# A change to a kernel

A Trainium2 kernel in raw Bass. Each change is traced through the code before it is run; then its result is given, and at the end why.

## The inputs

From the reference program:

~~~python
kernel_name = 'mk_adj_resnorm_d2_adj_r2_3f2e95'
~~~

The reference program's inputs, by name, type and shape:

~~~text
x: float32 [64, 128, 384]
adj: float32 [64, 128, 128]
L0_gnn_Wl: float32 [2, 384, 384]
L0_gnn_bl: float32 [2, 384]
L0_gnn_Ws: float32 [2, 384, 384]
L0_gnn_bs: float32 [2, 384]
L0_gnn_Wr: float32 [2, 384, 384]
L0_gnn_br: float32 [2, 384]
L0_gnn_ln_w: float32 [2, 384]
L0_gnn_ln_b: float32 [2, 384]
L1_gnn_wq: float32 [384, 384]
L1_gnn_bq: float32 [384]
L1_gnn_wk: float32 [384, 384]
L1_gnn_bk: float32 [384]
L1_gnn_wv: float32 [384, 384]
L1_gnn_bv: float32 [384]
L1_gnn_wo: float32 [384, 384]
L1_gnn_bo: float32 [384]
L1_gnn_w1: float32 [384, 1536]
L1_gnn_b1: float32 [1536]
L1_gnn_w2: float32 [1536, 384]
L1_gnn_b2: float32 [384]
L1_gnn_alpha1: float32 [384]
L1_gnn_gamma1: float32 [384]
L1_gnn_alpha2: float32 [384]
L1_gnn_gamma2: float32 [384]
~~~

## The kernel

This version passes the check below. Parts that the changes do not touch are left out, as marked.

~~~python
from contextlib import ExitStack
import concourse.bass as bass
from concourse import mybir
ALU = mybir.AluOpType
ACT = mybir.ActivationFunctionType
AX = mybir.AxisListType
F32 = mybir.dt.float32
F32R = mybir.dt.float32r
def phase_graph_conv(nc, ident, exponent, x_ring, x1_out, s_free, s_x1_in, x, adj, w_gcn, rows_gcn, x1, w_attn, w_split, n_batch, S, D, H):
    KC = D // 128
    N_LAYER = 2
    LN_EPS_GCN = 1e-12
# ... lines 13 to 15 left out
    RING = 4
    L, R, SELF = 0, 1, 2
    GAIN, SHIFT = 3, 4
    with ExitStack() as ctx:
        def sb(name, shape, dt=F32):
            return ctx.enter_context(nc.sbuf_tensor(name, shape, dt))
        def sem(name):
            return ctx.enter_context(nc.semaphore(name))
# ... lines 24 to 27 left out
        rows = [sb(f"a_rows{l}", [128, 5, D]) for l in range(N_LAYER)]
        x_in = x_ring
        adj_in = [sb(f"a_adj_in{s}", [128, S]) for s in range(RING)]
# ... lines 31 to 41 left out
        attn = sb("a_attn", [128, 2, S])
# ... lines 43 to 76 left out
        s_whi = sem("s_whi")
        s_wlo = [[sem(f"s_wlo{l}{m}") for m in range(3)] for l in range(N_LAYER)]
        s_in = [sem(f"s_in{s}") for s in range(RING)]
        s_t = sem("s_t")
# ... lines 81 to 112 left out
        s_o = sem("s_o")
        s_y = sem("s_y")
# ... lines 115 to 127 left out
        def wait(eng, s, value):
            if not isinstance(value, int) or value > 0:
                eng.wait_ge(s, value)
        def steps(eng, half):
            for t in range(RING):
                half(0, t, 0)
                if t > 0:
                    half(0, t, 1)
            with eng.Fori(0, n_batch // RING - 2) as i:
                for off in range(RING, 2 * RING):
                    half(i, off, 0)
                    half(i, off, 1)
            for t in range(n_batch - RING, n_batch):
                half(t // RING, t % RING, 0)
                half(t // RING, t % RING, 1)
            half(n_batch // RING, n_batch % RING, 1)
        def buffers_free(n):
            return 1 if isinstance(n, int) and n == 1 else n - 1
        def three_passes(eng, out, a, b, start, stop):
            a_hi, a_lo = a
            b_hi, b_lo = b
            eng.matmul(out, a_hi, b_hi, start=start, stop=False)
            eng.matmul(out, a_hi, b_lo, start=False, stop=False)
            return eng.matmul(out, a_lo, b_hi, start=False, stop=stop)
        def flat(ap):
            return ap.rearrange("p a b -> p (a b)")
# ... lines 154 to 175 left out
        with nc.Block() as block:
# ... lines 177 to 496 left out
            def _(pe):
# ... lines 498 to 511 left out
                def half(i, off, layer):
# ... lines 513 to 553 left out
                    for a in range(2):
                        mm = pe.transpose(p_aT[:, a * 128:(a + 1) * 128], attn[:, a, :], ident[:, :])
                    mm.then_inc(s_aT, 1)
# ... lines 557 to 560 left out
                    if first:
# ... lines 562 to 565 left out
                    pe.wait_ge(s_hr_lo, q + 1)
                    pe.wait_ge(s_aT_lo, q + 1)
                    wait(pe, s_ctx_s, q - 1)
                    three_passes(pe, p_ctx[par][:, 0:D], (aT_hi[:, 0, :], aT_lo[:, 0, :]), (hl_hi[:, :], hl_lo[:, :]),
                                 True, False)
# ... lines 571 to 577 stand in the diff
    NCH = H * HP // 128
    GB = 4
    NT = GB * S
    RMS_EPS = 1e-6
    SCALE = float(DH) ** -0.5
    XR = 4
    PERIOD = 2 * GB
    with ExitStack() as ctx:
        def sb(name, shape, dt=F32):
            return ctx.enter_context(nc.sbuf_tensor(name, shape, dt))
        def sem(name):
            return ctx.enter_context(nc.semaphore(name))
        (wq_hi, wq_lo), (wk_hi, wk_lo), (wv_hi, wv_lo), (wo_hi, wo_lo) = w_split
        w1_hi, w1_lo = w1_split
        b_qk = sb("b_b_qk", [128, 2, NCH])
        rows = sb("b_rows", [128, 4, D])
        w1_raw = [sb(f"b_w1_raw{s}", [128, NT]) for s in range(2)]
        x_in = x_ring
        x_res = [sb(f"b_x_res{s}", [128, D]) for s in range(2)]
        x_bo = [sb(f"b_x_bo{s}", [128, D]) for s in range(2)]
        adj_in = [sb(f"b_adj_in{p}", [128, GB, S]) for p in range(2)]
        xT_hi = [sb(f"b_xT_hi{p}", [128, KC, NT], F32R) for p in range(2)]
        xT_lo = [sb(f"b_xT_lo{p}", [128, KC, NT], F32R) for p in range(2)]
        q_sb, k_sb = ([sb(f"b_{a}{p}", [128, NT]) for p in range(2)] for a in "qk")
        v_sb = [sb(f"b_v{p}", [128, GB, D]) for p in range(2)]
        prob = [sb(f"b_prob{p}", [128, 2, GB, S]) for p in range(2)]
        neg_max = [sb(f"b_neg_max{p}", [128, 2 * GB]) for p in range(2)]
        row_sum = [sb(f"b_row_sum{p}", [128, 2, GB]) for p in range(2)]
        r_sum = [sb(f"b_r_sum{p}", [128, 2, GB]) for p in range(2)]
        pT_sb = sb("b_pT_sb", [128, 2 * GB, S])
        context = [sb(f"b_context{p}", [128, GB, D]) for p in range(2)]
        cT_hi = sb("b_cT_hi", [128, KC * 128], F32R)
        cT_lo = sb("b_cT_lo", [128, KC * 128], F32R)
        y = [sb(f"b_y{s}", [128, D]) for s in range(2)]
        square = sb("b_square", [128, D])
        sum_sq = [sb(f"b_sum_sq{s}", [128, 1]) for s in range(2)]
# ... lines 614 to 620 stand in the diff
        p_pT = ctx.enter_context(nc.psum_tensor("b_p_pT", [128, 2 * GB, S], F32))
        p_c = ctx.enter_context(nc.psum_tensor("b_p_c", [128, 512], F32))
        p_m = ctx.enter_context(nc.psum_tensor("b_p_m", [128, 512], F32))
        s_const = sem("b_s_const")
        s_small = sem("b_s_small")
        s_wload = [sem(f"b_s_wload{s}") for s in range(2)]
        s_whi, s_wlo = sem("b_s_whi"), sem("b_s_wlo")
        s_x = s_x1_in
        s_xr = [sem(f"b_s_xr{s}") for s in range(2)]
        s_adj = [sem(f"b_s_adj{p}") for p in range(2)]
        s_t, s_t_hi, s_t_lo = sem("b_s_t"), sem("b_s_t_hi"), sem("b_s_t_lo")
        s_q, s_q_sb = sem("b_s_q"), sem("b_s_q_sb")
        s_k, s_k_sb = sem("b_s_k"), sem("b_s_k_sb")
        s_v, s_v_sb = sem("b_s_v"), sem("b_s_v_sb")
        s_sc = sem("b_s_sc")
        s_logit = sem("b_s_logit")
        s_max = sem("b_s_max")
        s_exp = sem("b_s_exp")
        s_rsum = sem("b_s_rsum")
        s_pT, s_pT_sb = sem("b_s_pT"), sem("b_s_pT_sb")
        s_c = sem("b_s_c")
        s_cn = sem("b_s_cn")
        s_cT, s_cT_hi, s_cT_lo = sem("b_s_cT"), sem("b_s_cT_hi"), sem("b_s_cT_lo")
        s_o = sem("b_s_o")
# ... lines 645 to 651 stand in the diff
                self.static = isinstance(i, int)
                self.no = i * PERIOD + off
                self.exists = not self.static or 0 <= self.no < n_batch
                self.sub = off % GB
                self.par = (off // GB) % 2
                self.odd = off % 2
            def plus(self, d):
                return Item(self.i, self.off + d)
            def over(self, m):
                return self.i * (PERIOD // m) + self.off // m
        def wait(eng, s, value):
            if not isinstance(value, int) or value > 0:
                eng.wait_ge(s, value)
        def flat(ap):
            return ap.rearrange("p a b -> p (a b)")
        def t_bank(j):
            if j.static and j.no < 5:
# ... lines 669 to 681 stand in the diff
            b_hi, b_lo = b
            eng.matmul(out, a_hi, b_hi, start=start, stop=False)
            eng.matmul(out, a_hi, b_lo, start=False, stop=False)
            return eng.matmul(out, a_lo, b_hi, start=False, stop=stop)
        COLS = w1.shape[2] // NT
        N_PIECE = KC * COLS
        def w1_piece(j):
            k, c = divmod(j, COLS)
            c = slice(c * NT, (c + 1) * NT)
            return w1[k][:, c], w1_hi[:, k, c], w1_lo[:, k, c]
        def piece_at(n):
            j = n.no - (n_batch - PERIOD) if n.static else -1
            return j if 0 <= j < N_PIECE else None
# ... lines 695 to 707 stand in the diff
                    j = n.plus(7)
                    if j.exists and not (j.static and j.no < XR):
                        wait(sp, s_t, j.no - XR + 1)
                        sp.dma_start(x_in[j.off % XR][:, :], x1[j.no]).then_inc(s_x[j.off % XR], 16)
                    j = n.plus(5)
                    if j.exists and not (j.static and j.no < GB):
                        wait(sp, s_logit, j.no * 2 - 2 * (GB + j.sub))
                        sp.dma_start(adj_in[j.par][:, j.sub, :], adj[j.no]).then_inc(s_adj[j.par], 16)
                    j = n.plus(-4)
                    if j.exists:
                        wait(sp, s_xbo, j.no - 1)
                        sp.dma_start(x_res[j.odd][:, :], x1[j.no]).then_inc(s_xr[j.odd], 16)
                    j = n.plus(-7)
# ... lines 721 to 726 stand in the diff
                            wait(sp, s_wlo, j - 1)
# ... lines 728 to 736 stand in the diff
                pool.wait_ge(s_small, 16 * 5)
                def step(n):
                    j = n.plus(-5)
                    if j.exists:
                        pool.wait_ge(s_xr[j.odd], j.over(2) * 16 + 16)
                        wait(pool, s_y, j.no - 1)
                        pool.tensor_tensor(x_bo[j.odd][:, :], x_res[j.odd][:, :], rows[:, 0, :],
                                           ALU.add).then_inc(s_xbo, 1)
                    j = n.plus(-6)
                    if j.exists:
                        pool.wait_ge(s_ms, j.no + 1)
                        pool.tensor_tensor(r_rms[:, :], mean_sq[:, :], exponent[:, :], ALU.pow).then_inc(s_rms, 1)
# ... lines 749 to 755 stand in the diff
                    act.wait_ge(s_max, n.no * 2 + (h + 1))
                    if h == 0:
                        wait(act, s_rsum, n.no - 1)
                    for b in range(GB):
                        e = act.activation(prob[n.odd][:, h, b, :], prob[n.odd][:, h, b, :], ACT.Exp,
# ... lines 761 to 766 stand in the diff
                        act.wait_ge(s_t, j.no + 1)
                        act.activation(xT_hi[j.par][:, :, j.sub * S:(j.sub + 1) * S],
                                       t_bank(j)[:, 0:D].rearrange("p (k n) -> p k n", k=KC), ACT.Copy).then_inc(s_t_hi, 1)
                    j = n.plus(-1)
                    if j.exists:
                        act.wait_ge(s_pT, j.no + 1)
                        act.activation(flat(pT_sb[:, :, :]), flat(p_pT[:, :, :]), ACT.Copy).then_inc(s_pT_sb, 1)
# ... lines 774 to 776 left out
                    if j.exists:
                        act.wait_ge(s_cT, j.no + 1)
                        act.activation(cT_hi[:, :], p_m[:, 0:D], ACT.Copy).then_inc(s_cT_hi, 1)
                    j = n.plus(1)
                    if j.exists:
                        if j.static and j.no == 0:
                            act.wait_ge(s_small, 16 * 5)
                        act.wait_ge(s_q, j.no + 1)
                        act.activation(q_sb[j.odd][:, :], p_q[:, :], ACT.Identity,
                                       bias=b_qk[:, 0, j.sub:j.sub + 1]).then_inc(s_q_sb, 1)
                    if n.exists:
                        exps(n, 1).then_inc(s_exp, 1)
                    j = n.plus(1)
                    if j.exists:
                        act.wait_ge(s_k, j.no + 1)
                        act.activation(k_sb[j.odd][:, :], p_k[:, :], ACT.Identity,
# ... lines 793 to 809 stand in the diff
                        if j.static and j.no == 0:
                            dve.wait_ge(s_small, 16 * 5)
                        dve.wait_ge(s_v, j.no + 1)
                        dve.tensor_tensor(v_sb[j.par][:, j.sub, :], p_m[:, 0:D], rows[:, 3, :], ALU.add).then_inc(s_v_sb, 1)
                    if n.exists:
                        dve.wait_ge(s_adj[n.par], n.over(PERIOD) * (16 * GB) + 16 * GB)
                        wait(dve, s_pT, n.no - 1)
                        for h in range(2):
                            dve.wait_ge(s_sc, n.no * 2 + (h + 1))
                            dve.scalar_tensor_tensor(out=flat(prob[n.odd][:, h, :, :]), in0=flat(p_s[:, h, :, :]), scalar=SCALE,
                                                     in1=flat(adj_in[n.par][:, :, :]), op0=ALU.mult, op1=ALU.add)\
                               .then_inc(s_logit, 1)
                            dve.wait_ge(s_logit, n.no * 2 + (h + 1))
                            dve.tensor_reduce(neg_max[n.odd][:, h * GB:(h + 1) * GB], prob[n.odd][:, h, :, :], AX.X, ALU.max,
                                              negate=True).then_inc(s_max, 1)
                    j = n.plus(5)
                    if j.exists:
                        dve.wait_ge(s_t_hi, j.no + 1)
                        c = slice(j.sub * S, (j.sub + 1) * S)
                        dve.tensor_tensor(xT_lo[j.par][:, :, c], t_bank(j)[:, 0:D].rearrange("p (k n) -> p k n", k=KC),
                                          xT_hi[j.par][:, :, c].bitcast(F32), ALU.subtract).then_inc(s_t_lo, 1)
                    j = n.plus(-1)
                    if j.exists:
                        dve.wait_ge(s_exp, j.no + 1)
# ... lines 834 to 871 stand in the diff
                    c = slice(j.sub * 128, (j.sub + 1) * 128)
                    for k in range(KC):
                        mm = three_passes(pe, out[:, :], (hi[:, k, c], lo[:, k, c]),
                                          (xT_hi[j.par][:, k, :], xT_lo[j.par][:, k, :]), k == 0, k == KC - 1)
                    return mm
                def step(n):
                    if n.exists:
                        pe.wait_ge(s_q_sb, n.no + 1)
                        pe.wait_ge(s_k_sb, n.no + 1)
                        wait(pe, s_logit, n.no * 2)
                        for h in range(2):
                            r = slice(h * HP, h * HP + DH)
                            for b in range(GB):
                                c = slice(b * S, (b + 1) * S)
                                mm = pe.matmul(p_s[:, h, b, :], q_sb[n.odd][r, c], k_sb[n.odd][r, c], start=True, stop=True)
                            if h == 0:
                                mm.then_inc(s_sc, 1)
                        mm.then_inc(s_sc, 1)
                    j = n.plus(5)
                    if j.exists:
# ... lines 892 to 896 left out
                        for k in range(KC):
                            mm = pe.transpose(t_bank(j)[:, k * 128:(k + 1) * 128], x_in[j.off % XR][:, k * 128:(k + 1) * 128],
# ... lines 899 to 901 left out
                    if j.exists:
                        pe.wait_ge(s_exp, j.no + 1)
                        wait(pe, s_pT_sb, j.no)
                        for h in range(2):
                            for b in range(GB):
                                mm = pe.transpose(p_pT[:, h * GB + b, :], prob[j.odd][:, h, b, :], ident[:, :])
# ... lines 908 to 914 left out
                    if j.exists:
# ... lines 916 to 921 left out
                        for k in range(KC):
                            mm = pe.transpose(p_m[:, k * 128:(k + 1) * 128],
# ... lines 924 to 930 left out
                    if j.exists:
                        pe.wait_ge(s_cT_lo, j.no + 1)
                        for k in range(KC):
                            c = slice(k * 128, (k + 1) * 128)
                            mm = three_passes(pe, p_m[:, 0:D], (cT_hi[:, c], cT_lo[:, c]),
# ... lines 936 to 938 left out
                    if j.exists:
                        pe.wait_ge(s_pT_sb, j.no + 1)
                        pe.wait_ge(s_v_sb, j.no - j.sub + GB)
                        wait(pe, s_cn, j.no)
                        for h in range(2):
                            head = 2 * j.sub + h
                            d = slice(head * DH, (head + 1) * DH)
                            for b in range(GB):
                                i = h * GB + b
                                mm = pe.matmul(p_c[:, i * DH:(i + 1) * DH], pT_sb[:, i, :], v_sb[j.par][:, b, d],
                                               start=True, stop=True)
                        mm.then_inc(s_c, 1)
                    j = n.plus(3)
                    if j.exists:
                        pe.wait_ge(s_t_lo, j.no + 1)
                        if n.plus(-5).exists:
                            pe.wait_ge(s_y, n.plus(-5).no + 1)
                        elif n.plus(5).static and n.plus(5).no < 5:
                            wait(pe, s_v_sb, j.no)
                        elif n.plus(5).exists:
                            pe.wait_ge(s_t_lo, n.plus(5).no + 1)
                        for k in range(KC):
                            c = slice(j.sub * S, (j.sub + 1) * S)
                            mm = three_passes(pe, p_m[:, 0:D], (xT_hi[j.par][:, k, c], xT_lo[j.par][:, k, c]),
# ... lines 963 to 969 stand in the diff
    NG = n_batch // GB
    NT = GB * S
    RMS_EPS = 1e-6
    LN_EPS = 1e-5
    T_STEP = {2: 0, 4: 1, 6: 2, 8: 3}
    with ExitStack() as ctx:
        def sb(name, shape, dt=F32):
            return ctx.enter_context(nc.sbuf_tensor(name, shape, dt))
        def sem(name):
            return ctx.enter_context(nc.semaphore(name))
        w1_hi, w1_lo = w1_split
# ... lines 981 to 984 left out
        rows = sb("c_rows", [128, 3, D])
        x2_in = [sb(f"c_x2_in{p}", [128, GB, D]) for p in range(2)]
        x1_in = [sb(f"c_x1_in{p}", [128, GB, D]) for p in range(2)]
        xT_hi = [sb(f"c_xT_hi{p}", [128, KC, NT], F32R) for p in range(2)]
        xT_lo = [sb(f"c_xT_lo{p}", [128, KC, NT], F32R) for p in range(2)]
# ... lines 990 to 993 left out
        square = sb("c_square", [128, D])
        sum_sq = [sb(f"c_sum_sq{b}", [128, 1]) for b in range(GB)]
        mean_sq = [sb(f"c_mean_sq{b}", [128, 1]) for b in range(GB)]
        r_rms = [sb(f"c_r_rms{b}", [128, 1]) for b in range(GB)]
# ... lines 998 to 1004 left out
        def bank(name):
            return ctx.enter_context(nc.psum_tensor(name, [128, 512], F32))
# ... lines 1007 to 1009 left out
        s_small = sem("c_s_small")
        s_wload = [sem(f"c_s_wload{k}") for k in range(KC)]
        s_whi = sem("c_s_whi")
        s_wlo = sem("c_s_wlo")
        s_wlo_pool = sem("c_s_wlo_pool")
        s_x2 = [sem(f"c_s_x2_{p}") for p in range(2)]
        s_x1 = [sem(f"c_s_x1_{p}") for p in range(2)]
        s_t = sem("c_s_t")
# ... lines 1018 to 1027 left out
        s_y = sem("c_s_y")
        s_sq = sem("c_s_sq")
        s_ms = sem("c_s_ms")
        s_rms = sem("c_s_rms")
        s_z = sem("c_s_z")
# ... lines 1033 to 1037 left out
        s_o = sem("c_s_o")
        s_store = [sem(f"c_s_store{b}") for b in range(GB)]
        def wait(eng, s, value):
            if not isinstance(value, int) or value > 0:
                eng.wait_ge(s, value)
# ... lines 1043 to 1048 left out
        def is_last(i, p):
            return isinstance(i, int) and 2 * i + p == NG - 1
        def is_first(i, p):
            return isinstance(i, int) and 2 * i + p == 0
        def all_groups(eng, group):
            for p in range(2):
                group(0, p)
            with eng.Fori(1, NG // 2 - 1) as i:
# ... lines 1057 to 1060 left out
        x1_v = x1.rearrange("(g b) s d -> g s b d", b=GB)
        x2_v = x2.rearrange("(g b) s d -> g s b d", b=GB)
        W_PARTS = [tuple(half[:, k * (FC // KC):(k + 1) * (FC // KC), :].rearrange("p c n -> p (c n)")
                         for half in (w2_hi, w2_lo)) for k in range(KC)]
        def t_bank(b, first):
            return p_f2[b] if first else p_T
# ... lines 1067 to 1077 stand in the diff
                        wait(sp, s_y, batches(i, p, 0))
                        wait(sp, s_xb, batches(i, p, 0))
                        sp.dma_start(x2_in[1 - p][:, :, :], x2_v[groups(i, p) + 1]).then_inc(s_x2[1 - p], 16)
                        wait(sp, s_sum, batches(i, p, 0))
                        sp.dma_start(x1_in[1 - p][:, :, :], x1_v[groups(i, p) + 1]).then_inc(s_x1[1 - p], 16)
                    if not is_first(i, p):
                        for b in range(GB):
                            n = i * (2 * GB) + (p * GB + b - GB)
                            sp.wait_ge(s_o, n + 1)
                            sp.dma_start(out[n], o_out[b][:, :]).then_inc(s_store[b], 16)
                all_groups(sp, group)
                for b in range(GB):
                    n = n_batch - GB + b
                    sp.wait_ge(s_o, n + 1)
                    sp.dma_start(out[n], o_out[b][:, :]).then_inc(s_store[b], 16)
                for b in range(GB):
                    sp.wait_ge(s_store[b], 16 * NG)
            @block.gpsimd
            def _(pool):
                for k in range(1, KC):
                    hi, lo = W_PARTS[k]
                    pool.wait_ge(s_whi, k + 1)
# ... lines 1100 to 1118 left out
                def group(i, p):
                    if not is_first(i, p):
                        finals(i, p)
                    for b in range(GB):
                        pool.wait_ge(s_x2[p], i * 16 + 16)
                        pool.wait_ge(s_t, batches(i, p, b) + 1)
                        pool.tensor_tensor(x2_in[p][:, b, :], x2_in[p][:, b, :], rows[:, 0, :], ALU.add).then_inc(s_xb, 1)
                    for b in range(GB):
                        pool.wait_ge(s_x1[p], i * 16 + 16)
                        pool.tensor_tensor(x1_in[p][:, b, :], x1_in[p][:, b, :], rows[:, 2, :], ALU.add).then_inc(s_xg, 1)
# ... lines 1129 to 1131 left out
            def _(act):
                def transposed_hi(i, p, b, first=False):
                    act.wait_ge(s_t, batches(i, p, b) + 1)
                    act.activation(xT_hi[p % 2][:, :, b * S:(b + 1) * S],
                                   t_bank(b, first)[:, 0:D].rearrange("p (k n) -> p k n", k=KC),
# ... lines 1137 to 1143 stand in the diff
                weights_hi(0)
                def silu(n, par, f):
                    act.wait_ge(s_f1, n + 1)
                    wait(act, s_hid_lo, n)
                    act.activation(hid[:, :], p_f1[par][:, :], ACT.Silu, bias=b1_col[:, f:f + 1]).then_inc(s_silu, 1)
                def squares(i, p):
                    for b in range(GB):
                        n = batches(i, p, b)
                        act.wait_ge(s_y, n + 1)
                        wait(act, s_sq, n)
                        act.activation(square[:, :], y[b][:, :], ACT.Square,
# ... lines 1155 to 1160 stand in the diff
                    for f in range(FC):
                        if not (is_last(i, p) and f == FC - 1):
                            silu(chunks(i, p, f) + 1, (f + 1) % 2, (f + 1) % FC)
                        if f in T_STEP and not is_last(i, p):
                            transposed_hi(i, p + 1, T_STEP[f])
                        if f == 0 and not is_first(i, p):
                            squares(i, p - 1)
                all_groups(act, group)
                squares(NG // 2, -1)
            @block.vector
            def _(dve):
                def transposed_lo(i, p, b, first=False):
                    dve.wait_ge(s_t_hi, batches(i, p, b) + 1)
                    dve.tensor_tensor(xT_lo[p % 2][:, :, b * S:(b + 1) * S],
                                      t_bank(b, first)[:, 0:D].rearrange("p (k n) -> p k n", k=KC),
                                      xT_hi[p % 2][:, :, b * S:(b + 1) * S].bitcast(F32), ALU.subtract).then_inc(s_t_lo, 1)
                for b in range(GB):
                    transposed_lo(0, 0, b, True)
# ... lines 1179 to 1185 stand in the diff
                    dve.tensor_copy(hid_hi[par][:, :], hid[:, :]).then_inc(s_hid_hi, 1)
                    dve.wait_ge(s_hid_hi, n + 1)
                    dve.tensor_tensor(hid_lo[par][:, :], hid[:, :], hid_hi[par][:, :].bitcast(F32),
                                      ALU.subtract).then_inc(s_hid_lo, 1)
                def sums(i, p):
                    for b in range(GB):
# ... lines 1192 to 1195 left out
                        else:
                            dve.wait_ge(s_hid_used, chunks(i, p, FC))
                        dve.tensor_tensor(y[b][:, :], p_f2[b][:, 0:D], x2_in[p][:, b, :], ALU.add).then_inc(s_y, 1)
                def mean_square(n, b):
                    dve.wait_ge(s_sq, n + 1)
# ... lines 1201 to 1206 stand in the diff
                def statistics(n, b):
                    dve.wait_ge(s_sum, n + 1)
                    dve.bn_stats(stats[:, :], z[b][:, :]).then_inc(s_stats, 1)
                    dve.wait_ge(s_stats, n + 1)
# ... lines 1211 to 1213 left out
                    dve.tensor_scalar(var_eps[b][:, :], mv[b][:, 1:2], LN_EPS, None, ALU.add).then_inc(s_var, 1)
                def normalise(n, b, stores):
                    dve.wait_ge(s_rstd, n + 1)
                    wait(dve, s_store[b], stores)
                    dve.tensor_scalar(o_out[b][:, :], z[b][:, :], mv[b][:, 0:1], rstd[b][:, 0:1],
                                      ALU.subtract, ALU.mult).then_inc(s_o, 1)
                def finals(i, p, f):
                    for piece, lag in ((mean_square, 1), (scale_rms, 2), (statistics, 4)):
# ... lines 1222 to 1234 left out
                            finals(i, p, f)
                    sums(i, p)
                all_groups(dve, group)
                for f in range(FC):
                    finals(NG // 2, 0, f)
# ... lines 1240 to 1251 stand in the diff
                    c = slice(f * 128, (f + 1) * 128)
                    for k in range(KC):
                        pe.matmul(p_f1[par][:, :], w1_hi[:, k, c], xT_hi[p][:, k, :], start=(k == 0), stop=False)
                        pe.matmul(p_f1[par][:, :], w1_hi[:, k, c], xT_lo[p][:, k, :], start=False, stop=False)
                        mm = pe.matmul(p_f1[par][:, :], w1_lo[:, k, c], xT_hi[p][:, k, :], start=False, stop=(k == KC - 1))
                    mm.then_inc(s_f1, 1)
                def out_product(i, p, f):
                    n = chunks(i, p, f)
                    par = f % 2
                    pe.wait_ge(s_hid_lo, n + 1)
                    if is_first(i, p) and f % (FC // KC) == 0:
                        part = f // (FC // KC)
                        pe.wait_ge(s_wlo if part == 0 else s_wlo_pool, max(part, 1))
                    for b in range(GB):
                        if f == 0:
                            wait(pe, s_y, batches(i, p, b) - (GB - 1))
                        c = slice(b * S, (b + 1) * S)
                        pe.matmul(p_f2[b][:, 0:D], hid_hi[par][:, c], w2_hi[:, f, :], start=(f == 0), stop=False)
                        pe.matmul(p_f2[b][:, 0:D], hid_hi[par][:, c], w2_lo[:, f, :], start=False, stop=False)
                        mm = pe.matmul(p_f2[b][:, 0:D], hid_lo[par][:, c], w2_hi[:, f, :], start=False, stop=(f == FC - 1))
                        if b == GB - 1:
                            mm.then_inc(s_hid_used, 1)
# ... lines 1274 to 1291 left out
def make_constants(nc, ident, exponent):
    with nc.semaphore("k_s_const") as s_const, nc.Block() as block:
        @block.gpsimd
        def _(pool):
            pool.memset(ident[:, :], 0.0).then_inc(s_const, 1)
            pool.memset(exponent[:, :], -0.5)
            pool.wait_ge(s_const, 1)
            pool.affine_select(out=ident[:, :], in_=ident[:, :], compare_op=ALU.not_equal, fill=1.0,
                               base=0, pattern=[[-1, 128]], channel_multiplier=1)
def graph_stack_kernel(nc, x, adj, w_gcn, rows_gcn, w_attn, bqk, rows_at, w1, b1, w2, rows_ff, out):
    n_batch, S, D = x.shape
    F = b1.shape[0] * b1.shape[1]
    H = 2 * bqk.shape[3]
    KC = D // 128
    HP = 64
    x1 = nc.dram_tensor("x1_scratch", (n_batch, S, D), F32, kind="Internal").ap()
    x2 = nc.dram_tensor("x2_scratch", (n_batch, S, D), F32, kind="Internal").ap()
    with ExitStack() as ctx:
        def parts(name, cols, to):
            return [to.enter_context(nc.sbuf_tensor(f"{name}_{part}", [128, KC, cols], F32R)) for part in ("hi", "lo")]
        ident = ctx.enter_context(nc.sbuf_tensor("k_ident", [128, 128], F32))
        exponent = ctx.enter_context(nc.sbuf_tensor("k_exponent", [128, 1], F32))
# ... lines 1314 to 1330 stand in the diff
    P, D, F, H, L = 128, 384, 1536, 8, 2
    KC, FC = D // P, F // P
    a = {n: _np.asarray(v) for n, v in t.items()}
    def every_partition(*rows):
        stacked = _np.stack(rows)
        return _np.broadcast_to(stacked, (P, *stacked.shape))
    w = _np.stack([a['L0_gnn_Wl'], a['L0_gnn_Wr'], a['L0_gnn_Ws']], 1)
    w_gcn = w.transpose(0, 1, 3, 2).reshape(L, 3, KC, P, D).transpose(0, 1, 3, 2, 4).reshape(L, 3, P, KC * D)
    rows_gcn = _np.stack([a['L0_gnn_bl'], a['L0_gnn_br'], a['L0_gnn_bs'], a['L0_gnn_ln_w'], a['L0_gnn_ln_b']], 1)
    return {
        'x': a['x'],
        'adj': a['adj'],
        'w_gcn': w_gcn,
        'rows_gcn': _np.broadcast_to(rows_gcn[:, None], (L, P, 5, D)),
        'w_attn': _np.stack([a[f'L1_gnn_w{m}'] for m in 'qkvo']).reshape(4, KC, P, D).transpose(0, 2, 1, 3).reshape(4, P, KC * D),
        'bqk': _np.stack([a['L1_gnn_bq'], a['L1_gnn_bk']]).reshape(2, H // 2, 2, D // H).transpose(0, 2, 3, 1),
# ... lines 1347 to 1370 left out
~~~

## The check

Each version is built for the chip and then run in the instruction-level simulator with its race detector on. The run must end, and the outputs must be finite and agree with the reference within bounds. A version can fail by a data race, a semaphore race, a deadlock, NaN or inf, wrong values, a read of memory that it has not written, or a refusal by the build. The simulator fills memory that was never written with NaN and refuses most reads of bytes that still belong to an earlier tile. The race detector takes semaphore waits and drains, with what follows from them, as order. Queue order serves between TensorE's matmuls and transposes, except in the row-tile case below; on another engine it does not order a compute instruction's write after an earlier compute instruction's read, whatever the distance. It also counts as data races, when nothing orders them, two engines on one PSUM bank and 32-partition quadrant, reads included; two matmuls from different row tiles of one tiling mode into one bank and quadrant; and two Pool instructions in which different Q7 cores both read or both write the same 16 partitions, the cores being counted from each operand's start partition. A wait on an engine's compute instruction covers its earlier compute instructions. Most reads of SBUF or PSUM bytes last written under another tensor's name are refused, padding included.

## Change 1, to the kernel above

~~~diff
--- before.py
+++ after.py
@@ -571,7 +571,7 @@
                     three_passes(pe, p_ctx[par][:, 0:D], (aT_hi[:, 1, :], aT_lo[:, 1, :]), (hr_hi[:, :], hr_lo[:, :]),
                                  False, True).then_inc(s_ctx, 1)
                 steps(pe, half)
-def phase_attention(nc, ident, exponent, x_ring, s_x1_in, x1_stores, x1, adj, w_split, bqk, rows_at, x2, w1, w1_split, n_batch, S, D, H):
+def phase_attention(nc, ident, exponent, x_ring, x2_out, s_x1_in, x1_stores, s_x2_in, s_store, x1, adj, w_split, bqk, rows_at, x2, w1, w1_split, n_batch, S, D, H):
     KC = D // 128
     DH = D // H
     HP = 64
@@ -614,7 +614,6 @@
         mean_sq = sb("b_mean_sq", [128, 1])
         r_rms = sb("b_r_rms", [128, 1])
         z = sb("b_z", [128, D])
-        x2_out = [sb(f"b_x2_out{s}", [128, D]) for s in range(2)]
         p_q = ctx.enter_context(nc.psum_tensor("b_p_q", [128, NT], F32))
         p_k = ctx.enter_context(nc.psum_tensor("b_p_k", [128, NT], F32))
         p_s = ctx.enter_context(nc.psum_tensor("b_p_s", [128, 2, GB, S], F32))
@@ -645,7 +644,6 @@
         s_xbo = sem("b_s_xbo")
         s_y, s_sq, s_ms, s_rms = sem("b_s_y"), sem("b_s_sq"), sem("b_s_ms"), sem("b_s_rms")
         s_z, s_x2 = sem("b_s_z"), sem("b_s_x2")
-        s_store = [sem(f"b_s_store{s}") for s in range(2)]
         class Item:
             def __init__(self, i, off):
                 self.i, self.off = i, off
@@ -669,13 +667,18 @@
                 return (p_c, flat(p_pT[:, 0:GB, :]), flat(p_pT[:, GB:2 * GB, :]), flat(p_s[:, 0, :, :]), p_c)[j.no]
             return p_m
         LEAD, TAIL = 5, 7
-        def steps(eng, step):
+        last_group = [n_batch - GB + b for b in range(GB)]
+        cT_banks = (p_m, p_q, p_k, flat(p_s[:, 0, :, :]))
+        o_banks = (flat(p_s[:, 1, :, :]), flat(p_pT[:, 0:GB, :]), flat(p_pT[:, GB:2 * GB, :]), p_c)
+        cT_par = n_batch // GB % 2
+        last_cT = [(xT_hi[cT_par][:, :, b * S:(b + 1) * S], xT_lo[cT_par][:, :, b * S:(b + 1) * S]) for b in range(GB)]
+        def steps(eng, step, tail=1):
             for n in range(-LEAD, PERIOD):
                 step(Item(0, n))
             with eng.Fori(1, n_batch // PERIOD - 1) as i:
                 for off in range(PERIOD):
                     step(Item(i, off))
-            for n in range(n_batch - PERIOD, n_batch + TAIL):
+            for n in range(n_batch - PERIOD, n_batch + tail):
                 step(Item(0, n))
         def three_passes(eng, out, a, b, start, stop):
             a_hi, a_lo = a
@@ -695,13 +698,13 @@
         with nc.Block() as block:
             @block.sync
             def _(sp):
-                for b in range(GB):
-                    sp.dma_start(adj_in[0][:, b, :], adj[b]).then_inc(s_adj[0], 16)
+                sp.dma_start(rows[:, :, :], rows_at).then_inc(s_small, 16)
                 sp.wait_ge(s_const, 1)
                 for a in range(2):
                     for h in range(2):
                         sp.dma_start(b_qk[h * HP:h * HP + DH, a, :], bqk[a, h]).then_inc(s_small, 16)
-                sp.dma_start(rows[:, :, :], rows_at).then_inc(s_small, 16)
+                for b in range(GB):
+                    sp.dma_start(adj_in[0][:, b, :], adj[b]).then_inc(s_adj[0], 16)
                 for s, value in x1_stores:
                     sp.wait_ge(s, value)
                 def step(n):
@@ -721,6 +724,10 @@
                     if j.exists:
                         sp.wait_ge(s_x2, j.no + 1)
                         sp.dma_start(x2[j.no], x2_out[j.odd][:, :]).then_inc(s_store[j.odd], 16)
+                    if n.static and 0 <= n.no - n_batch < XR:
+                        sp.wait_ge(s_store[n.odd], 16)
+                        sp.wait_ge(s_t, n_batch)
+                        sp.dma_start(x_in[n.no % XR][:, :], x2[n.no % XR]).then_inc(s_x2_in, 16)
                     pieces = (0, 1) if piece_at(n) == 0 else (piece_at(n.plus(1)),)
                     for j in pieces:
                         if j is not None:
@@ -728,9 +735,7 @@
                             sp.dma_start(w1_raw[j % 2][:, :], w1_piece(j)[0]).then_inc(s_wload[j % 2], 16)
                 for m in range(-7, -LEAD):
                     step(Item(0, m))
-                steps(sp, step)
-                for s in range(2):
-                    sp.wait_ge(s_store[s], 16 * (n_batch // 2))
+                steps(sp, step, TAIL)
             @block.gpsimd
             def _(pool):
                 pool.memset(b_qk[:, :, :], 0.0).then_inc(s_const, 1)
@@ -749,7 +754,7 @@
                         pool.wait_ge(s_z, j.no + 1)
                         wait(pool, s_store[j.odd], j.over(2) * 16)
                         pool.tensor_tensor(x2_out[j.odd][:, :], z[:, :], rows[:, 2, :], ALU.add).then_inc(s_x2, 1)
-                steps(pool, step)
+                steps(pool, step, TAIL)
             @block.scalar
             def _(act):
                 def exps(n, h):
@@ -761,6 +766,11 @@
                                            bias=neg_max[n.odd][:, h * GB + b:h * GB + b + 1],
                                            accum_out=row_sum[n.odd][:, h, b:b + 1])
                     return e
+                def squares(j):
+                    act.wait_ge(s_y, j.no + 1)
+                    wait(act, s_sq, j.no)
+                    act.activation(square[:, :], y[j.odd][:, :], ACT.Square,
+                                   accum_out=sum_sq[j.odd][:, 0:1]).then_inc(s_sq, 1)
                 def step(n):
                     j = n.plus(5)
                     if j.exists:
@@ -793,17 +803,47 @@
                                        bias=b_qk[:, 1, j.sub:j.sub + 1]).then_inc(s_k_sb, 1)
                     j = n.plus(-5)
                     if j.exists:
-                        act.wait_ge(s_y, j.no + 1)
-                        wait(act, s_sq, j.no)
-                        act.activation(square[:, :], y[j.odd][:, :], ACT.Square,
-                                       accum_out=sum_sq[j.odd][:, 0:1]).then_inc(s_sq, 1)
+                        squares(j)
                     j = piece_at(n)
                     if j is not None:
                         act.wait_ge(s_wload[j % 2], 16 * (j // 2 + 1))
                         act.activation(w1_piece(j)[1], w1_raw[j % 2][:, :], ACT.Copy).then_inc(s_whi, 1)
                 steps(act, step)
+                for b, j in enumerate(last_group):
+                    act.wait_ge(s_cT, j + 1)
+                    act.activation(last_cT[b][0], cT_banks[b][:, 0:D].rearrange("p (k n) -> p k n", k=KC),
+                                   ACT.Copy).then_inc(s_cT_hi, 1)
+                for j in last_group:
+                    squares(Item(0, j))
             @block.vector
             def _(dve):
+                def divide_context(j):
+                    dve.wait_ge(s_c, j.no + 1)
+                    wait(dve, s_rsum, j.no + 1)
+                    for h in range(2):
+                        head = 2 * j.sub + h
+                        c = dve.tensor_tensor(context[j.par][:, :, head * DH:(head + 1) * DH],
+                                              p_c[:, h * GB * DH:(h + 1) * GB * DH].rearrange("p (b d) -> p b d", b=GB),
+                                              r_sum[j.odd][:, h, :].unsqueeze(2).broadcast_to([128, GB, DH]), ALU.mult)
+                    c.then_inc(s_cn, 1)
+                def mean_square(j):
+                    dve.wait_ge(s_sq, j.no + 1)
+                    dve.tensor_scalar(mean_sq[:, :], sum_sq[j.odd][:, :], 1.0 / D, RMS_EPS,
+                                      ALU.mult, ALU.add).then_inc(s_ms, 1)
+                def scale_rms(j):
+                    dve.wait_ge(s_rms, j.no + 1)
+                    wait(dve, s_x2, j.no)
+                    dve.scalar_tensor_tensor(out=z[:, :], in0=y[j.odd][:, :], scalar=r_rms[:, 0:1], in1=rows[:, 1, :],
+                                             op0=ALU.mult, op1=ALU.mult).then_inc(s_z, 1)
+                def residual_sum(j, product):
+                    dve.wait_ge(s_xbo, j.no + 1)
+                    wait(dve, s_z, j.no - 1)
+                    dve.wait_ge(s_o, j.no + 1)
+                    dve.tensor_tensor(y[j.odd][:, :], product[:, 0:D], x_bo[j.odd][:, :], ALU.add).then_inc(s_y, 1)
+                def w1_low(j):
+                    dve.wait_ge(s_whi, j + 1)
+                    _, hi, lo = w1_piece(j)
+                    dve.tensor_tensor(lo, w1_raw[j % 2][:, :], hi.bitcast(F32), ALU.subtract).then_inc(s_wlo, 1)
                 def step(n):
                     j = n.plus(2)
                     if j.exists:
@@ -834,38 +874,39 @@
                         dve.reciprocal(flat(r_sum[j.odd][:, :, :]), flat(row_sum[j.odd][:, :, :])).then_inc(s_rsum, 1)
                     j = n.plus(-2)
                     if j.exists:
-                        dve.wait_ge(s_c, j.no + 1)
-                        wait(dve, s_rsum, j.no + 1)
-                        for h in range(2):
-                            head = 2 * j.sub + h
-                            c = dve.tensor_tensor(context[j.par][:, :, head * DH:(head + 1) * DH],
-                                                  p_c[:, h * GB * DH:(h + 1) * GB * DH].rearrange("p (b d) -> p b d", b=GB),
-                                                  r_sum[j.odd][:, h, :].unsqueeze(2).broadcast_to([128, GB, DH]), ALU.mult)
-                        c.then_inc(s_cn, 1)
+                        divide_context(j)
                     j = n.plus(-5)
                     if j.exists:
                         dve.wait_ge(s_cT_hi, j.no + 1)
                         dve.tensor_tensor(cT_lo[:, :], p_m[:, 0:D], cT_hi[:, :].bitcast(F32), ALU.subtract).then_inc(s_cT_lo, 1)
                     j = n.plus(-6)
                     if j.exists:
-                        dve.wait_ge(s_sq, j.no + 1)
-                        dve.tensor_scalar(mean_sq[:, :], sum_sq[j.odd][:, :], 1.0 / D, RMS_EPS,
-                                          ALU.mult, ALU.add).then_inc(s_ms, 1)
-                        dve.wait_ge(s_rms, j.no + 1)
-                        wait(dve, s_x2, j.no)
-                        dve.scalar_tensor_tensor(out=z[:, :], in0=y[j.odd][:, :], scalar=r_rms[:, 0:1], in1=rows[:, 1, :],
-                                                 op0=ALU.mult, op1=ALU.mult).then_inc(s_z, 1)
+                        mean_square(j)
+                        scale_rms(j)
                     j = n.plus(-5)
                     if j.exists:
-                        dve.wait_ge(s_xbo, j.no + 1)
-                        dve.wait_ge(s_o, j.no + 1)
-                        dve.tensor_tensor(y[j.odd][:, :], p_m[:, 0:D], x_bo[j.odd][:, :], ALU.add).then_inc(s_y, 1)
+                        residual_sum(j, p_m)
                     j = piece_at(n.plus(-1))
                     if j is not None:
-                        dve.wait_ge(s_whi, j + 1)
-                        _, hi, lo = w1_piece(j)
-                        dve.tensor_tensor(lo, w1_raw[j % 2][:, :], hi.bitcast(F32), ALU.subtract).then_inc(s_wlo, 1)
+                        w1_low(j)
                 steps(dve, step)
+                divide_context(Item(0, n_batch - 1))
+                before = Item(0, n_batch - GB - 1)
+                mean_square(before)
+                for b, j in enumerate(last_group):
+                    dve.wait_ge(s_cT_hi, j + 1)
+                    hi, lo = last_cT[b]
+                    dve.tensor_tensor(lo, cT_banks[b][:, 0:D].rearrange("p (k n) -> p k n", k=KC), hi.bitcast(F32),
+                                      ALU.subtract).then_inc(s_cT_lo, 1)
+                scale_rms(before)
+                for b, j in enumerate(last_group):
+                    residual_sum(Item(0, j), o_banks[b])
+                    if b > 0:
+                        mean_square(Item(0, j - 1))
+                        scale_rms(Item(0, j - 1))
+                mean_square(Item(0, n_batch - 1))
+                scale_rms(Item(0, n_batch - 1))
+                w1_low(N_PIECE - 1)
             @block.tensor
             def _(pe):
                 def project(j, out, hi, lo):
@@ -963,7 +1004,23 @@
                                               (wv_hi[:, k, :], wv_lo[:, k, :]), k == 0, k == KC - 1)
                         mm.then_inc(s_v, 1)
                 steps(pe, step)
-def phase_feed_forward(nc, ident, exponent, x1, x2, w1_split, b1, w2, rows_ff, out, n_batch, S, D, F):
+                pe.wait_ge(s_cn, n_batch)
+                for b, j in enumerate(last_group):
+                    read, value = ((s_y, n_batch - GB), (s_q_sb, n_batch), (s_k_sb, n_batch), (s_logit, 2 * n_batch))[b]
+                    pe.wait_ge(read, value)
+                    for k in range(KC):
+                        mm = pe.transpose(cT_banks[b][:, k * 128:(k + 1) * 128],
+                                          context[Item(0, j).par][:, b, k * 128:(k + 1) * 128], ident[:, :])
+                    mm.then_inc(s_cT, 1)
+                pe.wait_ge(s_pT_sb, n_batch)
+                for b, j in enumerate(last_group):
+                    pe.wait_ge(s_cT_lo, j + 1)
+                    hi, lo = last_cT[b]
+                    for k in range(KC):
+                        mm = three_passes(pe, o_banks[b][:, 0:D], (hi[:, k, :], lo[:, k, :]),
+                                          (wo_hi[:, k, :], wo_lo[:, k, :]), k == 0, k == KC - 1)
+                    mm.then_inc(s_o, 1)
+def phase_feed_forward(nc, ident, exponent, x_ring, s_x2_in, x2_stores, x1, x2, w1_split, b1, w2, rows_ff, out, n_batch, S, D, F):
     KC = D // 128
     FC = F // 128
     GB = 4
@@ -1067,11 +1124,13 @@
         with nc.Block() as block:
             @block.sync
             def _(sp):
-                sp.dma_start(x2_in[0][:, :, :], x2_v[0]).then_inc(s_x2[0], 16)
                 sp.dma_start(b1_col[:, :], b1).then_inc(s_small, 16)
-                sp.dma_start(rows[:, :, :], rows_ff).then_inc(s_small, 16)
                 for k in range(KC):
                     sp.dma_start(w_raw[k][:, :], w2[k]).then_inc(s_wload[k], 16)
+                sp.dma_start(rows[:, :, :], rows_ff).then_inc(s_small, 16)
+                for s, value in x2_stores:
+                    sp.wait_ge(s, value)
+                sp.dma_start(x2_in[0][:, :, :], x2_v[0]).then_inc(s_x2[0], 16)
                 sp.dma_start(x1_in[0][:, :, :], x1_v[0]).then_inc(s_x1[0], 16)
                 def group(i, p):
                     if not is_last(i, p):
@@ -1137,7 +1196,6 @@
                                    ACT.Copy).then_inc(s_t_hi, 1)
                 for b in range(GB):
                     transposed_hi(0, 0, b, True)
-                act.wait_ge(s_small, 32)
                 def weights_hi(k):
                     act.wait_ge(s_wload[k], 16)
                     act.activation(W_PARTS[k][0], w_raw[k][:, :], ACT.Copy).then_inc(s_whi, 1)
@@ -1155,6 +1213,7 @@
                                        accum_out=sum_sq[b][:, 0:1]).then_inc(s_sq, 1)
                 def group(i, p):
                     if is_first(i, p):
+                        act.wait_ge(s_small, 32)
                         silu(0, 0, 0)
                         weights_hi(1)
                         weights_hi(2)
@@ -1179,7 +1238,6 @@
                 hi, lo = W_PARTS[0]
                 dve.wait_ge(s_whi, 1)
                 dve.tensor_tensor(lo, w_raw[0][:, :], hi.bitcast(F32), ALU.subtract).then_inc(s_wlo, 1)
-                dve.wait_ge(s_small, 32)
                 def hidden(n, par):
                     dve.wait_ge(s_silu, n + 1)
                     wait(dve, s_hid_used, n - 1)
@@ -1201,6 +1259,8 @@
                     dve.tensor_scalar(mean_sq[b][:, :], sum_sq[b][:, :], 1.0 / D, RMS_EPS,
                                       ALU.mult, ALU.add).then_inc(s_ms, 1)
                 def scale_rms(n, b):
+                    if isinstance(n, int) and n == 0:
+                        dve.wait_ge(s_small, 32)
                     dve.wait_ge(s_rms, n + 1)
                     dve.scalar_tensor_tensor(out=z[b][:, :], in0=y[b][:, :], scalar=r_rms[b][:, 0:1],
                                              in1=rows[:, 1, :], op0=ALU.mult, op1=ALU.mult).then_inc(s_z, 1)
@@ -1240,12 +1300,15 @@
             @block.tensor
             def _(pe):
                 def transposes(i, p, b, first=False):
-                    pe.wait_ge(s_x2[p % 2], i * 16 + 16 * (p // 2 + 1))
-                    if not first:
+                    if first:
+                        pe.wait_ge(s_x2_in, 16 * GB)
+                    else:
+                        pe.wait_ge(s_x2[p % 2], i * 16 + 16 * (p // 2 + 1))
                         wait(pe, s_t_lo, batches(i, p, b))
+                    src = x_ring[b][:, :] if first else x2_in[p % 2][:, b, :]
                     for k in range(KC):
                         mm = pe.transpose(t_bank(b, first)[:, k * 128:(k + 1) * 128],
-                                          x2_in[p % 2][:, b, k * 128:(k + 1) * 128], ident[:, :])
+                                          src[:, k * 128:(k + 1) * 128], ident[:, :])
                     mm.then_inc(s_t, 1)
                 def hidden_product(n, p, par, f):
                     wait(pe, s_silu, n - 1)
@@ -1314,17 +1377,22 @@
         w1_split = parts("k_w1", F, ctx)
         make_constants(nc, ident, exponent)
         RING = 4
+        x_ring = [ctx.enter_context(nc.sbuf_tensor(f"k_x_ring{s}", [128, D], F32)) for s in range(RING)]
+        x_out = [ctx.enter_context(nc.sbuf_tensor(f"k_x_out{s}", [128, D], F32)) for s in range(2)]
+        s_x1_in = [ctx.enter_context(nc.semaphore(f"s_x1_in{s}")) for s in range(RING)]
+        s_x2_in = ctx.enter_context(nc.semaphore("s_x2_in"))
+        s_x1_free = [ctx.enter_context(nc.semaphore(f"s_x1_free{s}")) for s in range(2)]
+        s_x2_store = [ctx.enter_context(nc.semaphore(f"s_x2_store{s}")) for s in range(2)]
+        x1_stores = [(s, 16 * (n_batch // 2 + 1)) for s in s_x1_free]
+        x2_stores = [(s, 16 * (n_batch // 2)) for s in s_x2_store]
         with ExitStack() as attn:
             w_split = [parts(f"k_w{m}", cols, attn) for m, cols in (("q", H * HP), ("k", H * HP), ("v", D), ("o", D))]
-            x_ring = [attn.enter_context(nc.sbuf_tensor(f"k_x_ring{s}", [128, D], F32)) for s in range(RING)]
-            x1_out = [attn.enter_context(nc.sbuf_tensor(f"k_x1_out{s}", [128, D], F32)) for s in range(2)]
-            s_x1_in = [attn.enter_context(nc.semaphore(f"s_x1_in{s}")) for s in range(RING)]
-            s_free = [attn.enter_context(nc.semaphore(f"s_x1_free{s}")) for s in range(2)]
-            phase_graph_conv(nc, ident, exponent, x_ring, x1_out, s_free, s_x1_in, x, adj, w_gcn, rows_gcn, x1,
+            phase_graph_conv(nc, ident, exponent, x_ring, x_out, s_x1_free, s_x1_in, x, adj, w_gcn, rows_gcn, x1,
                              w_attn, w_split, n_batch, S, D, H)
-            x1_stores = [(s, 16 * (n_batch // 2 + 1)) for s in s_free]
-            phase_attention(nc, ident, exponent, x_ring, s_x1_in, x1_stores, x1, adj, w_split, bqk, rows_at, x2, w1, w1_split, n_batch, S, D, H)
-        phase_feed_forward(nc, ident, exponent, x1, x2, w1_split, b1, w2, rows_ff, out, n_batch, S, D, F)
+            phase_attention(nc, ident, exponent, x_ring, x_out, s_x1_in, x1_stores, s_x2_in, s_x2_store, x1, adj,
+                            w_split, bqk, rows_at, x2, w1, w1_split, n_batch, S, D, H)
+        phase_feed_forward(nc, ident, exponent, x_ring, s_x2_in, x2_stores, x1, x2, w1_split, b1, w2, rows_ff, out,
+                           n_batch, S, D, F)
 _OUTS = [((64, 128, 384), 'float32')]
 def _laid_out(t):
     import numpy as _np
~~~

### Trace

1. Hunks in order.
- `phase_attention` takes `x2_out`, `s_x2_in` and `s_store` as arguments; local `b_x2_out` and `b_s_store` go.
- New lists `last_group` (60..63), `cT_banks`, `o_banks`, `cT_par`, `last_cT`; `steps` gets a `tail`, default 1.
- SP loads `rows` first and `adj_in` later, adds four loads of x2[0..3] into `x_in`, and drops its last store waits.
- SP and Pool keep TAIL = 7; ACT, DVE and PE stop at n = 64 and get an unrolled end.
- DVE pieces become functions; `residual_sum` gains a wait on `s_z`.
- The feed-forward phase waits for the x2 stores, transposes its first group from `x_ring`, and moves its `s_small` waits.
- `x_ring`, `x_out` and their semaphores move to the outer stack.

2. Sizes: n_batch 64, S 128, D 384, KC 3, GB 4, NT 512, PERIOD 8. With tail 1, the last part runs n = 56..64. At n = 64 the offsets reach item 63 (minus 1), 62 (minus 2), 59 (minus 5) and 58 (minus 6). Left over: divide 63, items 60..63 of the cT, output and squares work, mean square and scale of 59..63, and w1 piece 8 on DVE. N_PIECE = 3*3 = 9, and ACT's `piece_at(64)` is 8, so ACT finishes its pieces. DVE reaches piece 7 at n = 64, and `w1_low(N_PIECE - 1)` does 8. Nothing is lost or done twice.

3. PSUM banks on PE's tail. Is each bank free at its first new write?
- `p_m`: `s_y` >= 60 is `residual_sum` of 59, its last reader. The ACT and DVE cT reads of 59 precede it through `s_cT_lo` and `s_o`.
- `p_q` and `p_k`: `s_q_sb` and `s_k_sb` >= 64, the last reads by ACT.
- `p_s[:, 0]`: `s_logit` >= 128, two per item, all done. This also frees `p_s[:, 1]`, the first output bank.
- Both halves of `p_pT`: `s_pT_sb` >= 64.
- `p_c`: `s_cn` >= 64, after `divide_context` of 63.
Each half [4,128] fp32 is 2 KiB, one bank. The eight banks are distinct, so no output product shares a bank with a pending cT read.

4. SBUF for `last_cT`: cT_par = 16 % 2 = 0, while item 60 has par (60//4) % 2 = 1. Group 14 used `xT_hi[0]` last. Could ACT overwrite it too soon? ACT waits `s_cT` >= 61, raised by PE after all of its projections, and a wait covers PE's earlier instructions. DVE's own old reads of `xT_hi[0]` fed `s_t_lo`, which PE waited on. DVE writes `xT_lo[0]` after `s_cT_hi` >= 61, so behind the same PE instruction. Context is read at par 1, which holds group 15, after `s_cn` 64.

5. Shapes: the cT copy is [128,3,128] on both sides. Stationary operands `hi[:, k, :]` are [128,128] F32R, moving ones are 384 wide, within one bank. The transposes write fp32. DVE's subtraction has one PSUM input, and `hi.bitcast(F32)` is in SBUF. Legal.

6. DVE tail order: divide 63, mean 59, four cT_lo, scale 59, residual 60, residual 61, mean 60, scale 60, residual 62, mean 61, scale 61, residual 63, mean 62, scale 62, mean 63, scale 63. The residual now runs ahead of the previous item's mean.
- y[0] at residual 62: ACT's squares 60 read it; mean 60 waited `s_sq` >= 61. DVE's own scale 60 read it; `wait(dve, s_z, 61)` covers that. At residual 61 the wait is 60, scale 59. This closes the write after read on one engine.
- `sum_sq[0]` at squares 62: ACT waits `s_y` >= 63, which covers mean 60. Squares 61 needs mean 59, earlier than residual 61.
- `mean_sq`: mean 60 follows scale 59, which waited `s_rms` 60. `r_rms`: Pool's power for 60 waits `s_ms` 61, after scale 59. `z`: scale j waits `s_x2` >= j.
In the loop, residual j follows scale j-1, so `s_z` >= j-1 is already due; at j = 0 and 1 the value is not positive and is skipped.

7. Can the tail hang? Residual 60 needs xbo 60: SP loads x_res 60 at n = 64, waiting `s_xbo` >= 59, and Pool adds it at n = 65, before power 59. Scale 59 then gets `s_rms` 60. Residual 61 needs xbo 61 at Pool n = 66, behind x2 59 at n = 65, which in DVE's tail needs nothing past scale 59. Then mean 60, Pool power 60, and scale 60 finds `s_x2` 60 met by x2 59 at n = 65. Residual 62 needs xbo 62 at n = 67, waiting `s_y` >= 61. SP at n = 67 issues x_res 63 after `s_xbo` >= 62, before store 60. Residual 63 follows. The cycle is absent. PE's `s_y` >= 60 is met within DVE step 64, ahead of DVE's first tail wait.

8. SP's loads at n = 64..67: `sp.wait_ge(s_store[n.odd], 16)` and then x2[n.no % 4]. For x2[2] and x2[3], 16 names only the first store on that semaphore; the second would need 32. Is it open? At n = 64 SP has already waited `s_x2` >= 58 for store 57. Pool, before writing items 56 and 57, waited `s_store` at `j.over(2) * 16` = 28*16 = 448 on each parity. So stores 0..55 have landed, and SP inherits this through `s_x2`. The Trainium skill's DMA page asks for the full completion count before a dependent DMA; 448 is one. Since Pool waits before each reuse, only one store per semaphore is in flight, so no mixing of increments.
The ring slots: `s_t` >= 64 covers all PE reads of `x_in`. The four loads share `s_x2_in`, but the only wait is the total, 16*GB = 64.

9. Dropped store waits at the end of attention: stores of 62 and 63 may be in flight when the phase ends. They read `x_out`, which now stays allocated, and raise `s_x2_store`, also outer. SP in feed-forward waits 16*32 = 512 on each before reading x2. The other loads (`x_res`, `w1_raw`) were awaited by consumers.
`x_out` was also the source of the x1 stores. Pool's first write follows x_res 0, loaded by SP after the `x1_stores` waits. Ordered.

10. Attention start: `s_small` still gets 1 + 4 loads = 80, and b_qk loads still follow `s_const`. `s_adj[0]` still gets its four.

11. Feed-forward: the first transposes read `x_ring[b]`, written under the same tensor by the loads of x2[b], after `s_x2_in` 64. Pool still waits `s_x2[0]` before adding to `x2_in[0]`. SP's reload of `x2_in[0]` at (0,1) waits `s_y` and `s_xb` >= 4. The `s_small` total is 32. ACT waits it before `silu(0, 0, 0)`, the first use of `b1_col`; DVE waits it in `scale_rms` at n == 0, its first use of `rows`. Pool's wait lies among lines left out. The calls of `finals` are partly left out; batch 0 comes in static group (0,1), where n is a plain int.

12. Space: the attention phase loses 3072 bytes a partition. Feed-forward gains 9216; its visible and implied buffers make roughly 186 KB against 208 KiB. Some declarations are left out, but the margin is wide. Semaphores stay below the 256 on the core, of which some are reserved.

13. Weighing: no fault was followed to a failure. The riskiest new access is the load of x2[2] and x2[3] behind a wait of only 16; it is closed by Pool's `wait(pool, s_store[j.odd], j.over(2) * 16)` passed on through `sp.wait_ge(s_x2, j.no + 1)`. Next is residual before mean in the tail, closed by the new `s_z` wait. The forecast is a pass, with some doubt from the left-out lines.

Verdict before the run: it passes the check (chance of passing: 86 in 100).

### Result

The version passed the check.

## Why change 1 passed

A near version deadlocked:

~~~text
DeadlockException: Deadlock detected!
simulate(): machine quiescent with 13 timeline(s) still parked — deadlock:
  The program has branches, so an instruction said to be still to come may never run.
  Core 0: PE is stuck at I-8175 (EventSemaphore, just before kernel.py:1009): b_s_cn (Sem203) is 63 and must be >= 64. Everything found on this core that adds to it has run; DVE I-6064 (TensorTensor, kernel.py:872) is the last in program order.
  Core 0: ACT is stuck at I-5255 (Activation, kernel.py:814): b_s_cT (Sem204) is 60 and must be >= 61. PE I-8178 (Matmult, kernel.py:1009) would add 1, but comes 3 instructions after I-8175, where PE is stuck; 3 more instructions would add to it.
[cut]
~~~

From that version to this one:

~~~diff
--- before.py
+++ after.py
@@ -818,4 +818,13 @@
             @block.vector
             def _(dve):
+                def divide_context(j):
+                    dve.wait_ge(s_c, j.no + 1)
+                    wait(dve, s_rsum, j.no + 1)
+                    for h in range(2):
+                        head = 2 * j.sub + h
+                        c = dve.tensor_tensor(context[j.par][:, :, head * DH:(head + 1) * DH],
+                                              p_c[:, h * GB * DH:(h + 1) * GB * DH].rearrange("p (b d) -> p b d", b=GB),
+                                              r_sum[j.odd][:, h, :].unsqueeze(2).broadcast_to([128, GB, DH]), ALU.mult)
+                    c.then_inc(s_cn, 1)
                 def mean_square(j):
                     dve.wait_ge(s_sq, j.no + 1)
@@ -866,12 +875,5 @@
                     j = n.plus(-2)
                     if j.exists:
-                        dve.wait_ge(s_c, j.no + 1)
-                        wait(dve, s_rsum, j.no + 1)
-                        for h in range(2):
-                            head = 2 * j.sub + h
-                            c = dve.tensor_tensor(context[j.par][:, :, head * DH:(head + 1) * DH],
-                                                  p_c[:, h * GB * DH:(h + 1) * GB * DH].rearrange("p (b d) -> p b d", b=GB),
-                                                  r_sum[j.odd][:, h, :].unsqueeze(2).broadcast_to([128, GB, DH]), ALU.mult)
-                        c.then_inc(s_cn, 1)
+                        divide_context(j)
                     j = n.plus(-5)
                     if j.exists:
@@ -889,4 +891,5 @@
                         w1_low(j)
                 steps(dve, step)
+                divide_context(Item(0, n_batch - 1))
                 before = Item(0, n_batch - GB - 1)
                 mean_square(before)
~~~

The change stops DVE's steps at n = 64 instead of 70. At n = 64, `j = n.plus(-2)` reaches item 62, so item 63's context division has to be written out. PE's new tail begins with `pe.wait_ge(s_cn, n_batch)`, that is 64. The line that meets it is `divide_context(Item(0, n_batch - 1))`, placed before the first wait on `s_cT_hi` in DVE's tail.

The near version lacks that call. Its message says so: `b_s_cn` is 63 and must be >= 64, and everything that adds to it has run. PE therefore never issues the tail transposes that raise `s_cT` above 60, and ACT stays parked at `s_cT` >= 61.

The rule comes from the code and the message: a wait needs increments that add up to the value it names. In the earlier kernel `steps` ran to `n_batch + TAIL`, so the step at n = 65 divided item 63.

The early x2 loads also hold. `sp.wait_ge(s_store[n.odd], 16)` names too few stores for x2[2] and x2[3]. Pool's wait of 448 before writing items 56 and 57, carried to SP by `s_x2` >= 58, covers stores 0 to 55. A version without that chain was not run.

On a chip. No chip run of this version is shown, and a pass in the simulator leaves that open.

The trace in hindsight. The forecast was right. Step 2 decided it, by listing "divide 63" among the leftovers and finding nothing lost; step 3 ties `s_cn` >= 64 to that call. Step 7 looked for a cycle without naming this wait. Step 11 rested partly on left-out lines, for Pool's `s_small` wait and for `finals`. Step 12's "roughly 186 KB" is an estimate with declarations missing. The pass settles both doubts for the check: the kernel built, and no race or unwritten read appeared.

To carry over. When a software-pipelined loop's tail is shortened and written out by hand, list for each engine the last item that every stage reaches, and match the leftover stages with the final count each other engine waits for.
